# A change to a kernel

A Trainium2 kernel in Tile. Each change is traced through the code before it is run; then its result is given, and at the end why.

## The inputs

From the reference program:

~~~python
kernel_name = 'mk_macaron_d2_jaxref_r8_f7df9a'
~~~

The reference program's inputs, by name, type and shape:

~~~text
L0_attn_x: float32 [2, 1024, 256]
L0_attn_ln1_g: float32 [256]
L0_attn_ln1_b: float32 [256]
L0_attn_ln2_g: float32 [256]
L0_attn_ln2_b: float32 [256]
L0_attn_tm_decay: float32 [256]
L0_attn_tm_first: float32 [256]
L0_attn_tm_mk: float32 [1, 1, 256]
L0_attn_tm_mv: float32 [1, 1, 256]
L0_attn_tm_mr: float32 [1, 1, 256]
L0_attn_Wk: float32 [256, 256]
L0_attn_Wv: float32 [256, 256]
L0_attn_Wr: float32 [256, 256]
L0_attn_Wo: float32 [256, 256]
L0_attn_cm_mk: float32 [1, 1, 256]
L0_attn_cm_mr: float32 [1, 1, 256]
L0_attn_Wkey: float32 [1024, 256]
L0_attn_Wval: float32 [256, 1024]
L0_attn_Wcr: float32 [256, 256]
L0_ffn_gate_w: float32 [256, 8]
L0_ffn_w_gate: float32 [8, 256, 176]
L0_ffn_w_up: float32 [8, 256, 176]
L0_ffn_w_down: float32 [8, 176, 256]
L0_ffn_sw_gate: float32 [256, 352]
L0_ffn_sw_up: float32 [256, 352]
L0_ffn_sw_down: float32 [352, 256]
L1_attn_W_in: float32 [768, 256]
L1_attn_b_in: float32 [768]
L1_attn_W_out: float32 [256, 256]
L1_attn_b_out: float32 [256]
L1_ffn_gate_w: float32 [256, 32]
L1_ffn_wg: float32 [32, 256, 96]
L1_ffn_wu: float32 [32, 256, 96]
L1_ffn_wd: float32 [32, 96, 256]
L1_ffn_sg: float32 [256, 192]
L1_ffn_su: float32 [256, 192]
L1_ffn_sd: float32 [192, 256]
~~~

## The kernel

This version passes the check below. Parts that the changes do not touch are left out, as marked.

~~~python
from contextlib import ExitStack, contextmanager
import concourse.bass as bass
import concourse.tile as tile
from concourse import mybir
from concourse._compat import with_exitstack
from concourse.masks import make_identity, make_upper_triangular
F32 = mybir.dt.float32
I32 = mybir.dt.int32
AF = mybir.ActivationFunctionType
ALU = mybir.AluOpType
AX = mybir.AxisListType
P = 128
D = 256
DC = D // P
BATCH, SEQ = 2, 1024
NTOK = BATCH * SEQ
NT = NTOK // P
BT = 4
TB = BT * P
NB = NTOK // TB
TPB = SEQ // P
EPS = 1e-5
ROT = D // 2
FF = 4 * D
MOE = {
# ... lines 26 to 28 left out
def moe_blocks(m, tiles=NT):
    return (tiles * P * m["K"] + m["E"] * (P - 1)) // P
SURE = {"L0": moe_blocks(MOE["L0"]), "L1": 68}
ENGINES = (
# ... lines 33 to 38 left out
def macaron_kernel(ctx: ExitStack, tc: tile.TileContext, a: dict, out: bass.AP):
    nc = tc.nc
    ctx.enter_context(tc.block(schedule_with_timeline_sim=True))
    const = ctx.enter_context(tc.tile_pool(name="const", bufs=1))
    xpool = ctx.enter_context(tc.tile_pool(name="x", bufs=1))
    work = ctx.enter_context(tc.tile_pool(name="work", bufs=2))
    small = ctx.enter_context(tc.tile_pool(name="small", bufs=2))
    back = ctx.enter_context(tc.tile_pool(name="back", bufs=2))
    psum = ctx.enter_context(
        tc.tile_pool(name="psum", bufs=2, space=bass.MemoryType.PSUM)
    )
    def bank(tag, name):
        return psum.tile([P, TB], F32, tag=tag, name=name)
    ident = const.tile([P, P], F32, name="ident")
    make_identity(nc, ident)
    eps = const.tile([P, 1], F32, name="eps")
    nc.gpsimd.memset(eps, EPS)
    ones = const.tile([P, 1], F32, name="ones")
    nc.gpsimd.memset(ones, 1.0)
    SYNC = mybir.DependencyInfo(mybir.DependencyClass.Sync, mybir.DependencyReason.DATA)
    row128 = const.tile([P, P], F32, name="row128")
    with tc.tile_pool(name="numbers", bufs=1) as pool:
        numbers = pool.tile([P, P], I32, name="numbers")
# ... lines 62 to 64 left out
    before = const.tile([P, P], F32, name="before")
    make_upper_triangular(nc, before, 1.0, diag=False)
    every = const.tile([P, P], F32, name="every")
    nc.gpsimd.memset(every, 1.0)
    before128 = const.tile([P, 32], F32, name="before128")
    nc.vector.tensor_scalar(before128, before[:, 0:32], float(P), None, ALU.mult)
    upto128 = const.tile([P, 32], F32, name="upto128")
# ... lines 72 to 74 left out
    behind128 = const.tile([P, 32], F32, name="behind128")
    nc.vector.tensor_scalar(behind128, upto128, -1.0, float(P), ALU.mult, ALU.add)
    own128 = const.tile([P, 32], F32, name="own128")
    nc.vector.tensor_scalar(own128, ident[:, 0:32], float(P), None, ALU.mult)
    others128 = const.tile([P, 32], F32, name="others128")
    nc.vector.tensor_scalar(others128, own128, -1.0, float(P), ALU.mult, ALU.add)
    x = []
    for t in range(NT):
        xt = xpool.tile([P, D], F32, name=f"x{t}")
        x.append(xt)
    def load_x(b):
        for t in range(BT * b, BT * b + BT):
            nc.sync.dma_start(out=x[t], in_=a["x"][t * P : (t + 1) * P, :])
    def load_square(pool, name):
        rows, cols = a[name].shape
        w = pool.tile([P, rows // P, cols], F32, name=f"w_{name}")
        nc.sync.dma_start(out=w, in_=a[name].rearrange("(c p) o -> p c o", p=P))
        return w
    def statistics(src, n, name):
        mv = small.tile([P, n, 2], F32, tag="mv", name=f"mv_{name}", bufs=4)
        for i in range(n):
            st = small.tile([P, 6], F32, tag="st", name=f"st_{name}_{i}", bufs=4)
            nc.vector.bn_stats(st, src[i])
            nc.vector.bn_aggr(mv[:, i, :], st)
        rstd = small.tile([P, n], F32, tag="rstd", name=f"rstd_{name}", bufs=4)
        nc.scalar.activation(rstd, mv[:, :, 1], AF.Sqrt, bias=eps)
        nc.vector.reciprocal(rstd, rstd)
        shift = small.tile([P, n], F32, tag="shift", name=f"shift_{name}", bufs=4)
        nc.vector.scalar_tensor_tensor(shift, mv[:, :, 0], -1.0, rstd, ALU.mult, ALU.mult)
        return rstd, shift
    def normalize(src, dst, n, name):
        rstd, shift = statistics(src, n, name)
        for i in range(n):
            if i % 2:
                nc.scalar.activation(
                    dst[i], src[i], AF.Identity, bias=shift[:, i : i + 1], scale=rstd[:, i : i + 1]
                )
            else:
                nc.vector.tensor_scalar(
                    dst[i], src[i], rstd[:, i : i + 1], shift[:, i : i + 1], ALU.mult, ALU.add
                )
        return rstd, shift
    def transposed(src, c, name):
        pt = bank("pt", f"pt_{name}_{c}")
        for i in range(BT):
            nc.tensor.transpose(
                pt[:, i * P : (i + 1) * P], src[i][:, c * P : (c + 1) * P], ident
            )
        return pt
    def quad(pool, tag, name, bufs=None):
        t = pool.tile([P, BT, D], F32, tag=tag, name=name, bufs=bufs)
        return [t[:, i, :] for i in range(BT)]
    def route(w, lg, name, taken=None, comb=None):
        E, K = w["E"], w["K"]
        S = E + 8 - K
        s = small.tile([P, BT, S], F32, tag="s", name=f"s_{name}")
        nc.vector.memset(s, -1.0)
        sc = s[:, :, 0:E]
        if K == 2:
            mx = small.tile([P, BT], F32, tag="mx", name=f"mx_{name}")
# ... lines 135 to 139 left out
            tot = small.tile([P, BT], F32, tag="tot", name=f"tot_{name}")
# ... lines 141 to 147 left out
        m8 = small.tile([P, BT, 8], F32, tag="m8", name=f"m8_{name}")
# ... lines 149 to 151 left out
        rest = small.tile([P, BT, S], F32, tag="rest", name=f"rest_{name}")
        for i in range(BT):
            nc.vector.match_replace(rest[:, i, :], m8[:, i, :], s[:, i, :], -2.0)
        if taken is None:
            taken = small.tile([P, BT, E], F32, tag="taken", name=f"taken_{name}")
        nc.vector.tensor_scalar(taken, rest[:, :, 0:E], -1.5, None, ALU.is_lt)
        if comb is None:
            comb = small.tile([P, BT, E], F32, tag="comb", name=f"comb_{name}")
# ... lines 160 to 162 left out
        else:
            tot = small.tile([P, BT], F32, tag="tot", name=f"tot_{name}")
# ... lines 165 to 171 left out
    def sparse_tiles(pool, layer):
        m = MOE[layer]
        E, H = m["E"], m["H"]
        C = -(-H // P)
        HP = H // C
        SH = 2 * H
        SU = -(-4 * H // TB)
        SC = -(-SH // P)
# ... lines 180 to 182 left out
        return dict(
            m,
            C=C,
            HP=HP,
            SH=SH,
            SU=SU,
            rows=rows,
            gu=pool.tile([P, DC, E, 2, H], F32, name=f"{layer}gu"),
            sgu=pool.tile([P, DC, SU, 2, SH // SU], F32, name=f"{layer}sgu"),
            sdown=pool.tile([P, SC, D], F32, name=f"{layer}sdown"),
            router=pool.tile([P, DC, E], F32, name=f"{layer}router"),
        )
    def load_sparse(w, layer, down_pool, pieces, after_first=None):
        nc.sync.dma_start(
            out=w["router"], in_=a[f"{layer}_router"].rearrange("(c p) e -> p c e", p=P)
        )
        SH, SU, H, E = w["SH"], w["SU"], w["H"], w["E"]
        if down_pool is not None:
            w["down"] = down_pool.tile([w["HP"], E, w["C"], D], F32, name=f"{layer}down")
        for z, k in enumerate(("gate", "up")):
            for c in range(DC):
                nc.sync.dma_start(
                    out=w["sgu"][:, c, :, z, :],
                    in_=a[f"{layer}_{k}"][c * P : (c + 1) * P, 0:SH].rearrange(
                        "p (u w) -> p u w", u=SU
                    ),
                )
        for k, (r, m) in enumerate(w["rows"]):
            nc.sync.dma_start(
                out=w["sdown"][0:m, k, :], in_=a[f"{layer}_down"][r : r + m, :]
            )
        if after_first is not None:
            after_first()
        step = E // pieces
        for lo in range(0, E, step):
            cols = slice(SH + lo * H, SH + (lo + step) * H)
            for z, k in enumerate(("gate", "up")):
                for c in range(DC):
                    nc.sync.dma_start(
                        out=w["gu"][:, c, lo : lo + step, z, :],
                        in_=a[f"{layer}_{k}"][c * P : (c + 1) * P, cols].rearrange(
                            "p (e h) -> p e h", h=H
                        ),
                    )
            if down_pool is not None:
                load_down(w, layer, lo, step)
    def load_down(w, layer, lo, n):
        cols = slice(w["SH"] + lo * w["H"], w["SH"] + (lo + n) * w["H"])
        nc.sync.dma_start(
            out=w["down"][:, lo : lo + n, :, :],
            in_=a[f"{layer}_down"][cols, :].rearrange(
                "(e c p) d -> p e c d", c=w["C"], p=w["HP"]
            ),
        )
    def fill_slots(xs, n, behind=None):
        zero = const.tile([P, D], F32, tag="zero", name=f"zero_{n}")
        nc.gpsimd.memset(zero, 0.0)
        d = nc.sync.dma_start(
            out=xs.rearrange("(n p) d -> p n d", p=P),
            in_=zero.unsqueeze(1).to_broadcast([P, n, D]),
        )
        if behind is not None:
            tc.add_manual_dep(d.ins, behind.name, SYNC, reason="not beside the blocks' loads")
    BLOCK = {"L0": 2.45, "L1": 1.41}
    SHARED = {"L0": 4.0, "L1": 4.8}
    CALL = 1.27
    PAUSE = 1.4
    still = const.tile([P, 96], F32, name="still")
    pauses = {"on": True}
    class Clock:
        now = pool = 0.0
# ... lines 254 to 257 left out
        def called(self, d):
            self.row.append(d.ins)
            self.pool = max(self.pool, self.now) + CALL
            if len(self.row) == 3:
                if pauses["on"]:
                    self.pause()
                else:
                    self.row.clear()
                    self.still = d.ins
        def pause(self):
            with ExitStack() as st:
                for ins in self.row:
                    st.enter_context(tc.issue_after(ins))
                d = nc.gpsimd.memset(still, 0.0)
            for _ in range(4):
                with tc.issue_after(d.ins):
                    d = nc.gpsimd.memset(still, 0.0)
            self.row.clear()
            self.still = d.ins
            self.pool += PAUSE
        def call(self, rank):
            yield self.pool + 0.01 * rank
            while self.pool > self.now:
                yield self.pool + 0.01 * rank
        def forget(self):
            self.row.clear()
            self.still = None
            self.block.clear()
        def did(self, **kinds):
            for k, d in kinds.items():
                self.block[k] = d.ins
        def run(self, us):
            self.end = self.now + us
            while True:
                t = min(self.threads, default=None, key=lambda t: (t[0], t[1]))
                if t is None or t[0] > self.end:
                    break
                self.now = max(self.now, t[0])
                try:
                    t[0] = next(t[2])
                except StopIteration:
                    self.threads.remove(t)
            self.now = self.end
        def spent(self, us, gap):
            self.end += us
            return self.now + gap
        def begin(self, rank, thread):
            self.threads.append([self.now, rank, thread])
    clock = Clock()
    @contextmanager
    def in_turn():
        with ExitStack() as st:
            for ins in [clock.still] if clock.still is not None else []:
                st.enter_context(tc.issue_after(ins))
            for ins in clock.row:
                st.enter_context(tc.issue_after(ins))
            yield
    @contextmanager
    def behind_blocks():
        with ExitStack() as st:
            for d in clock.block.values():
                st.enter_context(tc.issue_after(d))
            yield
    HT = NT // 2
    QK = 3
    WHO = 4
    XB = 5
    def sparse_moe(layer, w, name, x, xs, ys, moe, given=None, out=None, bufs=2):
        E, K, H, C, HP = (w[k] for k in ("E", "K", "H", "C", "HP"))
        SH, SU, rows = w["SH"], w["SU"], w["rows"]
        NT = len(x)
        NB = NT // BT
        NBLK, sure = moe_blocks(w, NT), SURE[layer]
        first = [moe_blocks(w, BT * (g + 1)) for g in range(NB)]
        taken = moe.tile([P, NT, E], F32, tag="taken", name=f"taken_{name}", bufs=bufs)
        comb = moe.tile([P, NT, E], F32, tag="comb", name=f"comb_{name}", bufs=bufs)
        slot = moe.tile([P, NT, E], F32, tag="slot", name=f"slot_{name}", bufs=bufs)
        top = back.tile([P, NT, 8], F32, tag="top", name=f"top_{name}", bufs=2)
        idx = back.tile([P, NT, K], I32, tag="idx", name=f"idx_{name}", bufs=3)
        wk = back.tile([P, NT, K], F32, tag="wk", name=f"wk_{name}", bufs=2)
        who = moe.tile([1, P], I32, tag="who", name=f"who_{name}", bufs=bufs)
        used = moe.tile([1, 1], I32, tag="used", name=f"used_{name}", bufs=bufs)
# ... lines 340 to 343 left out
        home = {"pool": moe}
        def places(t):
            h, i = divmod(t, HT)
            if h not in xn:
                pool = home["pool"]
                xn[h] = pool.tile([P, HT, D], F32, tag="xn", name=f"xn_{name}_{h}", bufs=2)
                xT[h] = pool.tile([P, DC, SEQ], F32, tag="xT", name=f"xTs_{name}_{h}", bufs=2)
            return xn[h], xT[h], i
        sent = {}
        def features_of(b, xb, xbT, o, sub):
            normalize(x[BT * b : BT * b + BT], xb, BT, sub)
            for c in range(DC):
                nc.scalar.copy(xbT[:, c, o * P : o * P + TB], transposed(xb, c, sub))
# ... lines 357 to 374 left out
        def plan(g):
# ... lines 376 to 382 left out
            count = small.tile([E, 1], F32, tag="count", name=f"count_{sub}", bufs=2)
# ... lines 384 to 386 left out
                nc.vector.tensor_tensor(count, pc[0:E, 0:1], groups[-1]["count"], ALU.add)
            over = small.tile([E, hi], F32, tag="over", name=f"over_{sub}")
            nc.vector.tensor_scalar(over, steps128[0:E, 0:hi], count, None, ALU.is_lt)
            cum = small.tile([E, 1], F32, tag="cum", name=f"cum_{sub}", bufs=5)
            nc.vector.tensor_reduce(cum, over, AX.X, ALU.add)
            own = cum
            if g > 0:
                own = small.tile([E, 1], F32, tag="own", name=f"own_{sub}", bufs=2)
# ... lines 395 to 427 left out
            far = small.tile([P, 3, E], F32, tag="far", name=f"far_{sub}", bufs=2)
# ... lines 429 to 436 left out
            else:
                def wide(v):
                    return v.unsqueeze(1).to_broadcast([P, BT, E])
                was = groups[-1]["open"]
                step = small.tile([P, 2, E], F32, tag="step", name=f"step_{sub}", bufs=2)
# ... lines 442 to 476 left out
        def owners():
# ... lines 478 to 494 left out
            ends = small.tile([E, NB], F32, tag="ends", name=f"ends_{name}")
            nc.vector.tensor_copy(ends, pc[0:E, 0:NB])
            passed = small.tile([E, NB, P], F32, tag="passed", name=f"passed_{name}", bufs=1)
            for g in range(NB):
                nc.vector.tensor_scalar(
                    passed[:, g, :], row128[0:E, :], ends[:, g : g + 1], None, ALU.is_ge
                )
            po = bank("pt", f"owners_{name}")[0:1, 0:P]
            for g in range(NB):
                nc.tensor.matmul(
                    po, every[0:E, 0:1], passed[:, g, :], start=(g == 0), stop=(g == NB - 1)
                )
            whole = small.tile([1, P], F32, tag="whole", name=f"whole_{name}", bufs=1)
            nc.vector.tensor_scalar(whole, po, float(E), None, ALU.is_ge)
            for g in range(2, NB):
                nc.vector.scalar_tensor_tensor(
                    whole, po, float(g * E), whole, ALU.is_ge, ALU.add
                )
            nc.vector.scalar_tensor_tensor(whole, whole, -float(E), po, ALU.mult, ALU.add)
            nc.vector.tensor_scalar(who, whole, float(E - 1), None, ALU.min)
        def weights(h):
            ts = slice(HT * h, HT * h + HT)
            for k in range(K):
                same = moe.tile(
                    [P, HT, E], F32, tag="same", name=f"same_{name}_{h}_{k}", bufs=1
                )
                nc.vector.tensor_tensor(
                    same,
                    slot[:, ts, :],
                    top[:, ts, k : k + 1].to_broadcast([P, HT, E]),
                    ALU.is_equal,
                )
# ... lines 527 to 529 left out
        def part_of(t):
            parts[t] += 1
            if out is not None and parts[t] == 2:
                nc.sync.dma_start(out=out[t * P : (t + 1) * P, :], in_=x[t])
        def gates(dst, pg, width, sub):
            g = work.tile([P, width], F32, tag="g", name=f"g_{sub}", bufs=4)
            nc.scalar.activation(g, pg[:, 0:width], AF.Silu)
            nc.vector.tensor_tensor(dst, g, pg[:, width : 2 * width], ALU.mult)
        def shared_hidden(t):
            h = work.tile([P, SH], F32, tag="h", name=f"h_{name}_{t}")
            _, xbT, i = places(t)
            W = SH // SU
            for u in range(SU):
                pg = bank("pa" if u % 2 == 0 else "pb", f"pg_{name}_{t}_{u}")[:, 0 : 2 * W]
                for c in range(DC):
                    nc.tensor.matmul(
                        pg,
                        xbT[:, c, i * P : (i + 1) * P],
                        w["sgu"][:, c, u, :, :].rearrange("p z w -> p (z w)"),
                        start=(c == 0),
                        stop=(c == DC - 1),
                    )
                gates(h[:, u * W : (u + 1) * W], pg, W, f"{name}_{t}_{u}")
            return h
        def turn(h, pieces, sub):
            pt = bank("pt", f"ph_{sub}")
            n = len(pieces)
            hT = work.tile([P, n, P], F32, tag="hT", name=f"hT_{sub}", bufs=3)
            for k, (r, m) in enumerate(pieces):
                nc.tensor.transpose(pt[0:m, k * P : (k + 1) * P], h[:, r : r + m], ident)
            lo = 0
            while lo < n:
                hi = lo
                while hi < n and pieces[hi][1] == pieces[lo][1]:
                    hi += 1
                m = pieces[lo][1]
                nc.scalar.copy(
                    hT[0:m, lo:hi, :].rearrange("p k t -> p (k t)"), pt[0:m, lo * P : hi * P]
                )
                lo = hi
            return hT
        def shared(t0, t1):
            hs, hTs = {}, {}
            for q in range(t0, t1 + 2):
                if q < t1:
                    hs[q] = shared_hidden(q)
                if t0 <= q - 1 < t1:
                    hTs[q - 1] = turn(hs.pop(q - 1), rows, f"{name}_{q - 1}")
                if q >= t0 + 2:
                    t = q - 2
                    hT = hTs.pop(t)
                    py = bank("py", f"py_{name}_{t}")[:, 0:D]
                    for k, (r, m) in enumerate(rows):
                        nc.tensor.matmul(
                            py,
                            hT[0:m, k, :],
                            w["sdown"][0:m, k, :],
                            start=(k == 0),
                            stop=(k == len(rows) - 1),
                        )
                    nc.vector.scalar_tensor_tensor(x[t], py, 0.5, x[t], ALU.mult, ALU.add)
                    part_of(t)
                yield SHARED[layer] if q < t1 else 0.0
        pieces = [(k * HP, HP) for k in range(C)]
        xbs, xbTs, ws, bh, bhT = {}, {}, {}, {}, {}
        def fetch(b):
            xb = home["pool"].tile([P, D], F32, tag="xb", name=f"xb_{name}_{b}", bufs=XB)
            d = nc.sync.dma_start(out=xb, in_=xs[b * P : (b + 1) * P, :])
            for s in scattered:
                tc.add_manual_dep(d.ins, s.name, SYNC, reason="all tokens are at their slots")
            xbs[b] = xb
        def features(b):
            xb = xbs.pop(b)
            px = bank("pb", f"px_{name}_{b}")
            for c in range(DC):
                nc.tensor.transpose(
                    px[:, c * P : (c + 1) * P], xb[:, c * P : (c + 1) * P], ident
                )
            xbT = home["pool"].tile([P, DC, P], F32, tag="xbT", name=f"xbT_{name}_{b}", bufs=2)
            nc.scalar.copy(xbT.rearrange("p c t -> p (c t)"), px[:, 0 : DC * P])
            xbTs[b] = xbT
        def look_up(b):
            n = min(WHO, (sure if b < sure else NBLK) - b)
            regs = [nc.tensor.alloc_register(f"who_{name}_{b + i}") for i in range(n)]
            nc.tensor.load(regs, who[0:1, b : b + n])
            for i in range(n):
                ws[b + i] = nc.tensor.snap(regs[i], donate=True, min_val=0, max_val=E - 1)
        def inner(b):
            if b in (0, sure):
                look_up(b)
            xbT = xbTs.pop(b)
            e = ws[b]
            pg = bank("pa", f"pg_{name}_b{b}")[:, 0 : 2 * H]
            for c in range(DC):
                nc.tensor.matmul(
                    pg,
                    xbT[:, c, :],
                    w["gu"][:, c, bass.ds(e, 1), :, :].rearrange("p e z h -> p (e z h)"),
                    start=(c == 0),
                    stop=(c == DC - 1),
                )
            if (b + 1) % WHO == 0 and b + 1 < NBLK and b + 1 != sure:
                look_up(b + 1)
            h = work.tile([P, SH], F32, tag="h", name=f"h_{name}_b{b}")[:, 0:H]
            gates(h, pg, H, f"{name}_b{b}")
            bh[b] = h
        def outward(b):
            hT, e = bhT.pop(b), ws.pop(b)
            py = bank("py", f"py_{name}_b{b}")[:, 0:D]
            for k in range(C):
                mm = nc.tensor.matmul(
                    py,
                    hT[0:HP, k, :],
                    w["down"][:, bass.ds(e, 1), k, :].rearrange("p e d -> p (e d)"),
                    start=(k == 0),
                    stop=(k == C - 1),
                )
            yb = home["pool"].tile([P, D], F32, tag="yb", name=f"yb_{name}_{b}", bufs=3)
            clock.did(vector=nc.vector.tensor_copy(yb, py), tensor=mm)
            d = nc.sync.dma_start(out=ys[b * P : (b + 1) * P, :], in_=yb)
            stored.append(d.ins)
        gathered, latest, ready = {}, {}, set()
        def gather(t, k):
            yk = back.tile([P, D], F32, tag="yk", name=f"yk_{name}_{t}_{k}", bufs=8)
            n = first[t // BT]
            with in_turn():
                d = nc.gpsimd.indirect_dma_start(
                    out=yk,
                    out_offset=None,
                    in_=ys[0 : n * P, :],
# ... lines 660 to 662 left out
            for s in stored[0:n]:
                tc.add_manual_dep(d.ins, s.name, SYNC, reason="the blocks are done")
            gathered[t, k] = yk
        def add_back(t, k):
            added = nc.vector.scalar_tensor_tensor(
                x[t], gathered.pop((t, k)), wk[:, t, k : k + 1], x[t], ALU.mult, ALU.add
            )
            latest["add"] = added.ins
            if k == K - 1:
                part_of(t)
        def combine(g, rank=0, lag=4):
            open_ = []
            def add(n):
                while len(open_) > n:
                    with behind_blocks():
                        add_back(*open_.pop(0))
            for t in range(BT * g, BT * g + BT):
                for k in range(K):
# ... lines 681 to 685 left out
                    gather(t, k)
                    open_.append((t, k))
                    add(lag)
            for n in range(lag):
                yield clock.now + 0.8
                add(lag - 1 - n)
        def some(b0, b1):
            for q in range(b0, b1 + 4):
                if q < b1:
                    fetch(q)
                if b0 <= q - 1 < b1:
                    features(q - 1)
                if b0 <= q - 2 < b1:
                    inner(q - 2)
                if b0 <= q - 3 < b1:
                    bhT[q - 3] = turn(bh.pop(q - 3), pieces, f"{name}_b{q - 3}")
                if q >= b0 + 4:
                    outward(q - 4)
                yield
        def blocks():
            g = 0
            for n, _ in enumerate(some(0, sure)):
                if g < NB and n == first[g] + 3:
                    ready.add(g)
                    g += 1
                yield BLOCK[layer]
            if sure < NBLK:
                n = nc.values_load(
                    used,
                    engines=ENGINES,
                    min_val=0,
                    max_val=NBLK,
                    skip_runtime_bounds_check_because="a count of blocks of at most 128",
                )
                with tc.If(n > sure):
                    for _ in some(sure, NBLK):
                        pass
                clock.forget()
                ready.add(g)
                yield 0.0
        return dict(
            home=home,
            prep=prep,
            plan=plan,
            scatter=scatter,
            owners=owners,
            weights=weights,
            shared=shared,
            blocks=blocks,
            combine=combine,
            latest=latest,
            ready=ready,
            groups=NB,
        )
    rw = {}
    def load_rwkv(pool):
        for v in ("ln1_g", "ln1_b", "ln2_g", "ln2_b", "tm_first", "tm_mk", "tm_mv", "tm_mr", "cm_mk", "cm_mr"):
            t = pool.tile([P, DC], F32, name=f"v_{v}")
            with nc.allow_non_contiguous_dma(reason="256 numbers, once"):
                nc.sync.dma_start(out=t, in_=a[v].rearrange("(c p) -> p c", p=P))
            rw[v] = t
            if "_m" in v:
                u = pool.tile([P, DC], F32, name=f"u_{v}")
                nc.vector.tensor_scalar(u, t, -1.0, 1.0, ALU.mult, ALU.add)
                rw[f"1-{v}"] = u
        for m in ("WkT", "WvT", "WrT", "WoT", "WcrT", "WkeyT", "WvalT"):
            rw[m] = load_square(pool, m)
    def shifted(src, g, bias, tag, b, before, name):
        n = quad(rw["in"], "xn", f"n_{name}", bufs=1)
        normalize(src, n, BT, name)
        hT = rw["in" if tag == "h1T" else "pool"].tile(
            [P, DC, TB + 1], F32, tag=tag, name=f"hT_{name}", bufs=2
        )
        if before is None:
            nc.vector.memset(hT[:, :, 0:1], 0.0)
        else:
            nc.vector.tensor_copy(hT[:, :, 0:1], before[:, :, TB : TB + 1])
        for c in range(DC):
            nc.scalar.activation(
                hT[:, c, 1 : TB + 1],
                transposed(n, c, name),
                AF.Identity,
                bias=bias[:, c : c + 1],
                scale=g[:, c : c + 1],
            )
        return hT
    def mixed(hT, v, tag, name):
        o = rw["in" if tag == "mk" else "pool"].tile(
            [P, DC, TB], F32, tag=tag, name=f"{tag}_{name}", bufs=1
        )
        for c in range(DC):
            t = rw["in"].tile([P, TB], F32, tag="mixt", name=f"mixt_{tag}_{name}_{c}", bufs=2)
            nc.scalar.activation(t, hT[:, c, 0:TB], AF.Copy, scale=rw[f"1-{v}"][:, c : c + 1])
            nc.vector.scalar_tensor_tensor(
                o[:, c, :], hT[:, c, 1 : TB + 1], rw[v][:, c : c + 1], t, ALU.mult, ALU.add
            )
        return o
    def across(ps, w, oc, src):
        for c in range(DC):
            nc.tensor.matmul(
                ps,
                w[:, c, oc * P : (oc + 1) * P],
                src[:, c, :],
                start=(c == 0),
                stop=(c == DC - 1),
            )
    def down(ps, src, i, w):
        n = w.shape[1]
        for c in range(n):
            nc.tensor.matmul(
                ps,
                src[:, c, i * P : (i + 1) * P],
                w[:, c, :],
                start=(c == 0),
                stop=(c == n - 1),
            )
    held = {}
    def time_mix_job(b):
        name = f"tm_{b}"
        xb = x[BT * b : BT * b + BT]
        def prep():
            xl = quad(rw["in"], "xl", f"xl_{name}", bufs=3)
            normalize(xb, xl, BT, f"{name}_a")
            before = held[("h", b - 1)] if b * TB % SEQ else None
            held["h", b] = shifted(xl, rw["ln1_g"], rw["ln1_b"], "h1T", b, before, name)
            held["xl", b] = xl
        def main():
# ... lines 813 to 816 left out
            rv = pool.tile([P, DC, TB], F32, tag="rv", name=f"rv_{name}", bufs=1)
            for oc in range(DC):
# ... lines 819 to 824 left out
                ww = pool.tile([P, TB], F32, tag="ww", name=f"ww_{name}_{oc}", bufs=1)
                nc.scalar.activation(ww, pk, AF.Identity, bias=rw["tm_first"][:, oc : oc + 1])
                dp = pool.tile([P, TB], F32, tag="dp", name=f"dp_{name}_{oc}", bufs=1)
                nc.vector.scalar_tensor_tensor(dp, ww, -1e38, ww, ALU.max, ALU.subtract)
                e2 = pool.tile([P, TB], F32, tag="e2", name=f"e2_{name}_{oc}", bufs=1)
                nc.scalar.activation(e2, dp, AF.Exp, scale=-1.0)
                av = pool.tile([P, TB], F32, tag="av", name=f"av_{name}_{oc}", bufs=1)
# ... lines 832 to 834 left out
                sr = pool.tile([P, TB], F32, tag="sr", name=f"sr_{name}_{oc}", bufs=1)
# ... lines 836 to 844 left out
    def channel_mix_job(b):
        name = f"cm_{b}"
        xb = x[BT * b : BT * b + BT]
        def prep():
            before = held[("h2", b - 1)] if b * TB % SEQ else None
            held["h2", b] = shifted(
                held["xl", b], rw["ln2_g"], rw["ln2_b"], "h2T", b, before, name
            )
            for i in range(BT):
                nc.gpsimd.tensor_tensor(xb[i], xb[i], held["xl", b][i], ALU.add)
        def main():
# ... lines 856 to 860 left out
            sk = pool.tile([P, FF // P, TB], F32, tag="sk", name=f"sk_{name}", bufs=1)
# ... lines 862 to 866 left out
            for i in range(BT):
                pr = bank("pb", f"pcr_{name}_{i}")[:, 0:D]
                down(pr, cr, i, rw["WcrT"])
                sr = pool.tile([P, D], F32, tag="csr", name=f"csr_{name}_{i}", bufs=2)
# ... lines 871 to 877 left out
    at = {}
    def load_attention(pool):
        at["WinT"] = load_square(pool, "WinT")
        at["WoutT"] = load_square(pool, "WoutT")
        for k, n in (("b_in", 3 * D), ("b_out", D)):
            at[k] = pool.tile([P, n], F32, name=f"bc_{k}")
            nc.sync.dma_start(out=at[k], in_=a[k].partition_broadcast(P))
        at["turns"] = pool.tile([P, 2, TPB, ROT // 2], F32, name="at_turns")
    def load_turns(moe):
        for t in range(TPB):
            both = moe.tile([P, 2, ROT], F32, tag="turn", name=f"turn_table_{t}", bufs=2)
            for k, table in enumerate(("cos", "sin")):
                nc.sync.dma_start(out=both[:, k, :], in_=a[table][t * P : (t + 1) * P, :])
            nc.vector.tensor_copy(
                at["turns"][:, :, t, :],
                both.rearrange("p k (n two) -> p k n two", two=2)[:, :, :, 1],
            )
    def wait(done):
        while not done():
            yield clock.now + 1.0
    def attend(s, moe, added, result):
        name = f"at_{s}"
        xs = x[TPB * s : TPB * s + TPB]
        xl = moe.tile([P, TPB, D], F32, tag="xn", name=f"axl_{name}", bufs=2)
        xT = moe.tile([P, DC, SEQ], F32, tag="xT", name=f"axT_{name}", bufs=2)
        ss = small.tile([P, TPB], F32, tag="ss", name=f"ss_{name}")
        minus = {}
        def norms(g):
# ... lines 906 to 912 left out
            more = small.tile([P, BT], F32, tag="more", name=f"more_{name}_{g}")
# ... lines 914 to 918 left out
        def tile_of(t):
# ... lines 920 to 930 left out
            qk = moe.tile([P, 2, D], F32, tag="qk", name=f"qk_{name}_{t}", bufs=QK)
# ... lines 932 to 936 left out
            turn = moe.tile([P, 2, ROT], F32, tag="turn", name=f"turn_{name}_{t}", bufs=2)
# ... lines 938 to 968 left out
        for g in range(TPB // BT):
            yield from wait(lambda: g in added)
            with behind_blocks():
                norms(g)
# ... lines 973 to 980 left out
        wA = moe.tile([P, DC, D], F32, tag="qk", name=f"wA_{name}", bufs=QK)
        pA = bank("pt", f"pA_{name}")
        A = small.tile([P, DC], F32, tag="A", name=f"A_{name}")
# ... lines 984 to 998 left out
        def out_of(t):
            po = bank("py", f"po_{name}_{t}")[:, 0:D]
            down(po, xT, t, wA)
            g, i = divmod(t, BT)
            nc.vector.scalar_tensor_tensor(
                xs[t], po, minus[g][:, i : i + 1], xs[t], ALU.add, ALU.add
            )
        result.update(out_of=out_of, given=(xl, xT))
    def run(jobs, begun):
        for j, (_, main) in enumerate(jobs):
            nxt = jobs[j + 1][0] if j + 1 < len(jobs) and j + 1 >= begun else None
            for n, _ in enumerate(main()):
                if nxt is not None and n == 1:
                    nxt()
                    nxt = None
            if nxt is not None:
                nxt()
    xs, ys = {}, {}
    for k, layer, tiles in (("L0", "L0", NT), ("A", "L1", HT), ("B", "L1", HT)):
        n = moe_blocks(MOE[layer], tiles)
        xs[k] = tc.dram_tile([n * P, D], F32, name=f"xs_{k}")
        ys[k] = tc.dram_tile([n * P, D], F32, name=f"ys_{k}")
    load_x(0)
    l0_stack = ExitStack()
    l0_pool = l0_stack.enter_context(tc.tile_pool(name="l0", bufs=1, side="right"))
    w0 = sparse_tiles(l0_pool, "L0")
    def rest_of_x():
        for b in range(1, NB):
            load_x(b)
        fill_slots(xs["L0"], moe_blocks(MOE["L0"]))
    load_sparse(w0, "L0", l0_pool, 4, after_first=rest_of_x)
    rwkv = [time_mix_job(0)]
    def slots_of(b):
        def slots():
            m0["prep"](b)
            m0["plan"](b)
            every_step(m0["scatter"](b))
        return slots
    for b in range(1, NB):
        rwkv += [time_mix_job(b), channel_mix_job(b - 1)]
    rwkv.append(channel_mix_job(NB - 1))
    def all_of(part):
        for us in part:
            clock.run(us)
    def every_step(part):
        clock.pool = 0.0
        for _ in part:
            clock.pool = 0.0
    def given_rows(m, groups, added, rank=0):
        for g in groups:
            yield from wait(lambda: g in m["ready"])
            yield clock.now + 3.0
            yield from m["combine"](g, rank)
            added.add(g)
    def begin(m):
        for g in range(m["groups"]):
            m["prep"](g)
            m["plan"](g)
            every_step(m["scatter"](g))
        m["owners"]()
    fill = []
    def settle(*done):
        while not all(d() for d in done):
            if fill:
                all_of(fill.pop(0))
            else:
                clock.run(1.0)
    def shared_of(m):
        fill.extend(m["shared"](t, t + 2) for t in range(0, HT, 2))
    def filled():
        while fill:
            all_of(fill.pop(0))
    with ExitStack() as rwkv_stack:
        weights = rwkv_stack.enter_context(tc.tile_pool(name="rwkvw", bufs=1))
        rw["in"] = rwkv_stack.enter_context(tc.tile_pool(name="rwkv_in", bufs=1))
        begun = 2
        with tc.tile_pool(name="moe_L0_0", bufs=1) as pool:
# ... lines 1076 to 1078 left out
            for h in range(2):
                m["weights"](h)
            every_step(m["shared"](0, HT))
            added = set()
            def first_jobs():
                for b in range(begun):
                    yield from wait(lambda: b in added)
                    rwkv[b][0]()
            clock.begin(0, given_rows(m, range(NB), added))
            clock.begin(1, first_jobs())
            all_of(m["blocks"]())
            all_of(m["shared"](HT, NT))
            settle(lambda: NB - 1 in added)
        for h in range(2):
            fill_slots(xs["AB"[h]], moe_blocks(MOE["L1"], HT), behind=m["latest"]["add"])
            fill_slots(
                ys["AB"[h]][SURE["L1"] * P :, :],
                moe_blocks(MOE["L1"], HT) - SURE["L1"],
                behind=m["latest"]["add"],
            )
        clock.forget()
        rw["pool"] = rwkv_stack.enter_context(tc.tile_pool(name="rwkv", bufs=1))
        early_pool = l0_stack.enter_context(tc.tile_pool(name="early", bufs=1, side="right"))
# ... lines 1102 to 1112 left out
    moe_pool = ctx.enter_context(tc.tile_pool(name="moe", bufs=1))
    l1_pool = ctx.enter_context(tc.tile_pool(name="l1", bufs=1))
    w1 = sparse_tiles(l1_pool, "L1")
    load_sparse(w1, "L1", None, 4)
    m0["home"]["pool"] = moe_pool
    for b in range(NB):
        slots_of(b)()
    m0["owners"]()
    every_step(m0["shared"](0, HT))
    for h in range(2):
        m0["weights"](h)
    m1, m2, planning = {}, {}, []
    summed0 = {0}
    added0, summed, ready1, ready2 = set(), {0}, [set(), set()], [set(), set()]
    sent1, sent2 = [set(), set()], [set(), set()]
    def half(n, h, **more):
        k = "AB"[h]
        return sparse_moe(
            "L1", w1, f"L1_{n}{k}", x[HT * h : HT * h + HT], xs[k], ys[k], moe_pool, **more
        )
    def onward(m, g, planned):
        with behind_blocks():
            m["prep"](g)
        yield clock.spent(6.0, 12.0)
        if g == 0:
            yield from wait(lambda: not planning)
            planning.append(m)
        with behind_blocks():
            m["plan"](g)
        yield clock.spent(3.5, 7.0)
        planned.add(g)
        if g == m["groups"] - 1:
            planning.pop()
    def first_pass(h):
        for g in range(2):
            yield from wait(lambda: 2 * h + g in added0)
            if g == 0:
                yield from wait(lambda: h in summed0)
                m1[h] = half(0, h)
            yield from onward(m1[h], g, ready1[h])
        with behind_blocks():
            m1[h]["owners"]()
            m1[h]["weights"](0)
        yield clock.now
    def second_pass(h):
        added, result = set(), {}
        clock.begin(0, given_rows(m1[h], range(2), added))
        yield from wait(lambda: h in summed)
        yield from attend(h, moe_pool, added, result)
        m2[h] = half(
            1,
            h,
            given=result["given"],
            out=out[HT * h * P : (HT * h + HT) * P, :],
        )
        for g in range(2):
            with behind_blocks():
                for t in range(BT * g, BT * g + BT):
                    result["out_of"](t)
            yield clock.spent(7.0, 8.0)
            yield from onward(m2[h], g, ready2[h])
        with behind_blocks():
            m2[h]["owners"]()
            m2[h]["weights"](0)
        yield clock.now
    def sends(m, planned, sent, h, rank):
        for g in range(2):
            yield from wait(lambda: g in planned[h])
            yield from m[h]["scatter"](g, rank)
            sent[h].add(g)
    def between():
        yield from given_rows(m0, (0, 1), added0)
        yield from wait(lambda: 0 in ready1[0])
        yield from m1[0]["scatter"](0)
        yield from given_rows(m0, (2,), added0)
        yield from wait(lambda: 1 in ready1[0])
        yield from m1[0]["scatter"](1)
        sent1[0].add(1)
        yield from given_rows(m0, (3,), added0)
        for g in range(2):
            yield from wait(lambda: g in ready1[1])
            yield from m1[1]["scatter"](g)
        sent1[1].add(1)
    clock.begin(0, between())
    for h in range(2):
        clock.begin(1 + h, first_pass(h))
    all_of(m0["blocks"]())
    all_of(m0["shared"](HT, NT))
    summed0.add(1)
    settle(lambda: 1 in ready1[0])
    l0_stack.close()
    at_pool = ctx.enter_context(tc.tile_pool(name="attention", bufs=1, side="right"))
    w1["down"] = at_pool.tile([w1["HP"], w1["E"], w1["C"], D], F32, name="L1down")
# ... lines 1206 to 1208 left out
    load_turns(moe_pool)
    shared_of(m1[0])
    settle(lambda: 1 in sent1[0])
    filled()
    clock.begin(1, second_pass(0))
    clock.begin(1, sends(m2, ready2, sent2, 0, 1))
    all_of(m1[0]["blocks"]())
    settle(lambda: 1 in sent1[1])
    shared_of(m1[1])
    clock.begin(3, second_pass(1))
    clock.begin(2, sends(m2, ready2, sent2, 1, 2))
    all_of(m1[1]["blocks"]())
    filled()
    summed.add(1)
    settle(lambda: 1 in ready2[0])
    shared_of(m2[0])
    settle(lambda: 1 in sent2[0])
    filled()
    done = [set(), set()]
    clock.begin(4, given_rows(m2[0], range(2), done[0], 4))
    all_of(m2[0]["blocks"]())
    settle(lambda: 1 in sent2[1])
    clock.begin(5, given_rows(m2[1], range(2), done[1], 5))
    all_of(m2[1]["blocks"]())
    pauses["on"] = False
    all_of(m2[1]["shared"](0, HT))
    settle(lambda: 1 in done[0], lambda: 1 in done[1])
def kernel(**inputs):
    import numpy as np
    import concourse.bacc as bacc
    from concourse.bass_utils import run_bass_kernel_spmd
    i = {k: np.asarray(v) for k, v in inputs.items()}
    f32 = np.float32
    def experts(w):
        return w.transpose(1, 0, 2).reshape(w.shape[1], -1)
    arrays = {"x": i["L0_attn_x"].reshape(NTOK, D)}
    for layer, src, (g, u, d, sg, su, sd) in (
        ("L0", "L0_ffn_", ("w_gate", "w_up", "w_down", "sw_gate", "sw_up", "sw_down")),
        ("L1", "L1_ffn_", ("wg", "wu", "wd", "sg", "su", "sd")),
    ):
        w = {k: i[src + k] for k in (g, u, d, sg, su, sd)}
        arrays[f"{layer}_router"] = i[src + "gate_w"]
        arrays[f"{layer}_gate"] = np.concatenate([w[sg], experts(w[g])], axis=1)
        arrays[f"{layer}_up"] = np.concatenate([w[su], experts(w[u])], axis=1)
        arrays[f"{layer}_down"] = np.concatenate([w[sd], w[d].reshape(-1, D)], axis=0)
    for k in ("ln1_g", "ln1_b", "ln2_g", "ln2_b", "tm_first", "tm_mk", "tm_mv", "tm_mr", "cm_mk", "cm_mr"):
        arrays[k] = i[f"L0_attn_{k}"].reshape(D)
    for k in ("Wk", "Wv", "Wr", "Wo", "Wcr", "Wkey", "Wval"):
        arrays[f"{k}T"] = i[f"L0_attn_{k}"].T
    arrays["WinT"] = i["L1_attn_W_in"].T
    arrays["WoutT"] = i["L1_attn_W_out"].T
    arrays["b_in"] = i["L1_attn_b_in"]
    arrays["b_out"] = i["L1_attn_b_out"]
    inv = f32(1) / (10000.0 ** (np.arange(0, ROT, 2) / ROT)).astype(f32)
    ang = np.repeat(np.arange(SEQ, dtype=f32)[:, None] * inv[None, :], 2, axis=-1)
    sign = np.tile(np.array([-1.0, 1.0], f32), ROT // 2)
    arrays["cos"] = np.cos(ang).astype(f32)
    arrays["sin"] = (np.sin(ang) * sign).astype(f32)
    nc = bacc.Bacc("TRN2", target_bir_lowering=False, num_devices=1)
    sent, aps = {}, {}
    for k, v in arrays.items():
        v = np.ascontiguousarray(v)
        sent[f"in_{k}"] = v
        aps[k] = nc.dram_tensor(
            f"in_{k}", v.shape, mybir.dt.from_np(v.dtype), kind="ExternalInput"
        ).ap()
    out = nc.dram_tensor("out", (NTOK, D), F32, kind="ExternalOutput").ap()
    with tile.TileContext(nc) as tc:
        macaron_kernel(tc, aps, out)
    r = run_bass_kernel_spmd(nc, [sent], core_ids=[0])
    return r.results[0]["out"].reshape(BATCH, SEQ, D)
~~~

## The check

Each version is built for the chip and then run in the instruction-level simulator with its race detector on. The run must end, and the outputs must be finite and agree with the reference within bounds. A version can fail by a data race, a semaphore race, a deadlock, NaN or inf, wrong values, a read of memory that it has not written, or a refusal by the build. The simulator fills memory that was never written with NaN and refuses most reads of bytes that still belong to an earlier tile. Tile gives a tile its slot at its first write; tiles of one tag take their slots in the order in which the code first writes them, while other ready work may be reordered; a deadlock over slots is found when the kernel is built.

## Change 1, to the kernel above

~~~diff
--- before.py
+++ after.py
@@ -237,6 +237,7 @@
     def fill_slots(xs, n, behind=None):
         zero = const.tile([P, D], F32, tag="zero", name=f"zero_{n}")
         nc.gpsimd.memset(zero, 0.0)
+        return
         d = nc.sync.dma_start(
             out=xs.rearrange("(n p) d -> p n d", p=P),
             in_=zero.unsqueeze(1).to_broadcast([P, n, D]),
~~~

### Trace

1. The diff has one hunk. In `fill_slots`, a bare `return` follows `nc.gpsimd.memset(zero, 0.0)`. The `dma_start` that writes zeros over all of `xs` and the `tc.add_manual_dep(... behind.name ...)` no longer run. Touched: DRAM tiles `xs["L0"]`, `xs["A"]`, `xs["B"]`, and the tail of `ys["A"]`, `ys["B"]` from row `SURE["L1"] * P`. The tag `zero` in `const` (bufs=1) is still written by the memset.

2. Who else writes `xs`? It is made by `tc.dram_tile([n * P, D], F32, name=f"xs_{k}")`. The calls are `fill_slots(xs["L0"], moe_blocks(MOE["L0"]))`, then for h in 0, 1 `fill_slots(xs["AB"[h]], ...)` and `fill_slots(ys["AB"[h]][SURE["L1"] * P :, :], ...)`. The only other writer named is `scatter`, whose body is partly left out; the dep text "all tokens are at their slots" in `fetch` shows that it puts token rows at slots. Nothing printed loads zeros elsewhere.

3. How many rows does scatter write? Each token has K choices, so at most NT*P*K rows are sent. The block count is `(tiles * P * m["K"] + m["E"] * (P - 1)) // P`. With tiles=16 that is 16K + E*127//128, so the row count exceeds the sent rows by nearly E*127. That slack is the padding of each expert's group up to whole blocks of 128. Rows of padding inside a block are sent by no token. The MOE constants are left out, but for any E > 1 this slack is positive.

4. Could every slot be full by chance? The total number of rows is larger than the number sent, for every routing. Under the planner, groups g open new blocks with `over`, `cum`, `open`; a partly filled block remains for experts whose count is not a multiple of 128. With token counts drawn by a router, some of the blocks in `some(0, sure)` hold unsent rows. For L0, `SURE = {"L0": moe_blocks(MOE["L0"])}` is the entire bound, so all NBLK blocks are processed unconditionally, the last ones included. Rows past the last used block are then certainly unwritten.

5. First trip: `fetch(0)` reads `xs[0 : P, :]` into `xb`, all 128 rows. Middle trip: block b reads `xs[b * P : (b + 1) * P, :]`. Last trip: b = NBLK - 1, rows up to n*P. Total rows read by L0 are NBLK*128, against at most 2048*K written. The shortfall is at least E*127 - 127 rows, positive for E >= 2. So `fetch` reads DRAM that nothing has written.

6. Does the read itself stop the check, or does it carry NaN on? The simulator fills never-written memory with NaN. The DMA's source then holds NaN rows. Next, `features` does `nc.tensor.transpose(px[...], xb[...], ident)`, a matmul against the identity by the Trainium skill's TensorE page (`out = in.T @ identity`). Either NaN stays in its own column or, through the products with zero, spreads over all tokens of the block.

7. Would padding NaN stay harmless if each row stayed separate? Gathers read only token slots, and `ys` rows from padding are not gathered by in-range slots. In a transpose kept as pure movement, the hidden row of each padding token would remain its own row. However, the NaN is in the rows that `fetch` reads regardless. The check covers NaN turning up on the way as well as in an output, so row separation does not save it.

8. Is it a stale-tile read or out of bounds? `xs` tiles are separate DRAM tiles with no earlier owner printed. All indices stay within n*P. The observable at the first event is a NaN in the fetched data; a plain DMA of unwritten DRAM is not shown to be refused, since the filling with NaN is the described means of detection.

9. Ordering and space: the removed DMA took with it only its own waits. `scatter` loses a write-after-write predecessor, which cannot produce a race. The `ys` tail also loses its zeros: `gather` has `in_=ys[0 : n * P, :]`, and when `tc.If(n > sure)` is not taken the tail is unwritten, though indices would point only to used blocks. Repeated `zero` memsets with bufs=1 have no reader and cannot form a slot cycle. No allocation grows.

10. Weighing: the unwritten padding rows of `xs["L0"]` are read on every schedule in the first sparse pass, earlier than anything in L1. The forecast is failure by NaN on the way, with a reported read of unwritten memory as the nearest alternative label.

Verdict before the run: it produces NaN or inf (chance of passing: 4 in 100).

### Result

The version produced NaN or inf.

~~~text
NonfiniteError: xs_L0_127 has 26112 nan elements, 79.6875%
~~~

## Why change 1 failed

Another version passed the same check. Against the failing version (the hunks that bear on the fault; 10 others are left out):

~~~diff
--- before.py
+++ after.py
@@ -237,7 +237,6 @@
     def fill_slots(xs, n, behind=None):
         zero = const.tile([P, D], F32, tag="zero", name=f"zero_{n}")
         nc.gpsimd.memset(zero, 0.0)
-        return
         d = nc.sync.dma_start(
             out=xs.rearrange("(n p) d -> p n d", p=P),
             in_=zero.unsqueeze(1).to_broadcast([P, n, D]),
~~~

The added `return` in `fill_slots` leaves `zero` written but never sent, so no zeros reach `xs`. Only `scatter` then writes it, at token slots, at most 2048·K rows for L0. The blocks number `(tiles * P * m["K"] + m["E"] * (P - 1)) // P`, so for two or more experts rows remain that no token fills. `SURE["L0"]` is the same count, so every block is fetched in full by `nc.sync.dma_start(out=xb, in_=xs[b * P : (b + 1) * P, :])`.

The message fits: 26112 / 0.796875 = 32768 = 128 × 256, one block's window. 26112 / 256 = 102 rows are NaN and 26 are written. The reader is likely `fetch`; the message names only the `xs_L0` side, and whether 127 is a block or a serial number is not shown.

Hunk 1 of the repair deletes the `return`, which cures it by writing the padding. The deciding rule is the check's own: memory never written holds NaN. Chip harm is unclear. Stale DRAM would be finite or not. Padding rows stay separate in the expert matmuls; whether a NaN or inf stays in its own row in the identity transpose in `features` is left open. Not run.

The trace in hindsight. The forecast was right. Steps 3 to 5 decided it: block rows exceed sent rows, and L0 fetches them all. Recounted, the shortfall of at least 127·E − 127 rows holds. Step 2 rested on the left-out body of `scatter`, and step 9 guessed that gather indices stay within used blocks. Step 6 left open whether NaN spreads in the transpose; the message names `xs` and does not settle that. It does settle step 8's doubt over labels: the read is reported as NaN, not as a refused read.

To carry over. When a zero fill of a padded slot buffer is removed, compare the rows the scatter can write with the rows the block fetches read; any surplus is read unwritten.
